# A change to a kernel

A Trainium2 kernel in raw Bass. Each change is traced through the code before it is run; then its result is given, and at the end why.

## The inputs

From the reference program:

~~~python
kernel_name = 'mk_conv_seq_d4_conv_nchw16_8d143f'
~~~

The reference program's inputs, by name, type and shape:

~~~text
x: float32 [8, 16, 512, 512]
L0_conv_w1: float32 [16, 16, 3, 3]
L0_conv_b1: float32 [16]
L0_conv_w2: float32 [16, 16, 3, 3]
L0_conv_b2: float32 [16]
L1_conv_w1: float32 [16, 16, 3, 3]
L1_conv_b1: float32 [16]
L1_conv_w2: float32 [16, 16, 3, 3]
L1_conv_b2: float32 [16]
L3_conv_w1: float32 [16, 16, 3, 3]
L3_conv_b1: float32 [16]
L3_conv_w2: float32 [16, 16, 3, 3]
L3_conv_b2: float32 [16]
~~~

## The kernel

This version passes the check below. Parts that the changes do not touch are left out, as marked.

~~~python
import numpy as np
import concourse.bass as bass
from concourse import mybir
from contextlib import ExitStack
F32 = mybir.dt.float32
F32R = mybir.dt.float32r
I32 = mybir.dt.int32
ALU = mybir.AluOpType
ACT = mybir.ActivationFunctionType
AX = mybir.AxisListType
C, H, W = 16, 512, 512
ROWS = 6
TILES = -(-(H + 1) // ROWS)
PAIR = 2 * C
LEAD = 2
BLK = 8
LOSS_TH = 10.0
FLAT_TH = 1e-6
MAGIC = 1.5 * 2.0**23
# ... lines 20 to 31 left out
def build_phase_a(nc, x, bands_d, bias_d, mask_d, x2, consts, gmax):
    images = x.shape[0]
# ... lines 34 to 36 left out
    XR, YR = 4, 8
    with ExitStack() as ctx:
        def sb(name, shape, dt=F32):
            return ctx.enter_context(nc.sbuf_tensor(name, shape, dt))
        def sem(name):
            return ctx.enter_context(nc.semaphore(name))
# ... lines 43 to 56 left out
        ps = [ctx.enter_context(nc.psum_tensor(f"ps{k}", [128, 2, W], F32)) for k in range(4)]
        params_in = sem("params_in")
        zeroed = sem("zeroed")
# ... lines 60 to 72 left out
        d_ready = sem("d_ready")
        tile_max_ready = sem("tile_max_ready")
        acc_done = sem("acc_done")
        max_ready = sem("max_ready")
        block = ctx.enter_context(nc.Block())
        N_ZERO = 13
        def steps(eng, step):
            for s in range(UA):
                step(s, s, lambda d, r, s=s: (s + d) // r)
            with eng.Fori(0, n_steps // UA - 1) as i:
                for j in range(UA, 2 * UA):
                    step(UA * i + j, j, lambda d, r, j=j: UA // r * i + (j + d) // r)
        @block.sync
        def _(sp):
            sp.dma_start(w_raw[:, :, :, :], bands_d).then_inc(params_in, 16)
            sp.dma_start(bias_t[:, :], bias_d).then_inc(params_in, 16)
            sp.dma_start(mask[:, :, :], mask_d[:, 0:4, 0:n_steps]).then_inc(params_in, 16)
            sp.wait_ge(zeroed, N_ZERO)
            sp.dma_start(x2[0:LEAD * C, :], zeros[0:LEAD * C, :]).then_inc(lead_stored, 16)
            def rows(b, h, k):
                return x[b, :, bass.ds(h, k), :].rearrange("c h w -> h c w")
            def load(n, slot, b, t, edge=None):
                sp.wait_ge(y_main, n + 1)
                top, low = xw[64:128, slot, :], xw[0:64, slot, :]
                if edge == "first":
                    sp.dma_start(top, zeros[64:128, 0:W]).then_inc(x_in[slot], 16)
                else:
                    sp.dma_start(top, rows(b, ROWS * t - 4, 4)).then_inc(x_in[slot], 16)
                if edge == "last":
                    sp.dma_start(xw[32:64, slot, :], zeros[32:64, 0:W]).then_inc(edge_zeroed, 16)
                    sp.wait_ge(edge_zeroed, 16 * (b + 1))
                    sp.dma_start(xw[0:32, slot, :], rows(b, ROWS * t, 2)).then_inc(x_in[slot], 16)
                else:
                    sp.dma_start(low, rows(b, ROWS * t, 4)).then_inc(x_in[slot], 16)
            with sp.Fori(0, images // 2) as u:
                for v in range(2):
                    b, first = 2 * u + v, TILES * v
                    n0 = 2 * TILES * u + first
                    load(n0, first % XR, b, 0, "first")
                    with sp.Fori(0, (TILES - 2) // XR) as i:
                        for j in range(1, XR + 1):
                            load(n0 + (XR * i + j), (first + j) % XR, b, XR * i + j)
                    last = TILES - 1
                    load(n0 + last, (first + last) % XR, b, last, "last")
            for n in range(n_tiles, n_steps + 1):
                load(n, n % XR, 0, 1)
            sp.wait_ge(lead_stored, 16)
        @block.gpsimd
        def _(pool):
            pool.memset(zeros[:, :], 0.0).then_inc(zeroed, 1)
            pool.memset(acc[:, :], 0.0).then_inc(zeroed, 1)
            pool.memset(ow[:, :, :], 0.0).then_inc(zeroed, 1)
            pool.memset(yw[:, :, :], 0.0).then_inc(zeroed, 1)
            pool.memset(hw[1][:, :, :], 0.0).then_inc(zeroed, 1)
            def step(s, at, _):
                if at >= 7:
# ... lines 129 to 135 stand in the diff
            steps(pool, step)
            pool.wait_ge(max_ready, 1)
            pool.partition_all_reduce(gmax[:, 1:2], gmax[:, 0:1], 128, bass.bass_isa.ReduceOp.max) \
                .then_inc(max_ready, 1)
            pool.wait_ge(max_ready, 2)
        @block.tensor
        def _(pe):
            pe.wait_ge(w_split, 2)
            def step(s, at, _):
                for k in range(4):
                    if at < 2 * k:
                        continue
                    n, r = s - 2 * k, (at - 2 * k) % 2
                    pe.wait_ge(lo_ready[k], n + 1)
                    if at - 2 * k >= 2:
                        if k in (0, 2):
                            pe.wait_ge(h_filled[k + 1], 2 * n - 3)
                        else:
                            pe.wait_ge(t_ready[k], n - 1)
                    out = ps[k][:, r, :]
                    for kw in range(3):
                        h, l = hi[k][:, r, kw:kw + W], lo[k][:, r, kw:kw + W]
                        pe.matmul(out, hi_w[:, k, kw, :], h, start=kw == 0, stop=False)
                        pe.matmul(out, hi_w[:, k, kw, :], l, start=False, stop=False)
                        last = pe.matmul(out, lo_w[:, k, kw, :], h, start=False, stop=kw == 2)
                    last.then_inc(conv_done[k], 1)
            steps(pe, step)
        @block.scalar
        def _(act):
            act.wait_ge(params_in, 48)
            nc.scalar.activation(hi_w[:, :, :, :], w_raw[:, :, :, :], ACT.Copy).then_inc(w_split, 1)
            def split_x(n, r, slot, rounds):
                act.wait_ge(x_in[slot], 32 * (rounds + 1))
                nc.scalar.activation(hi[0][:, r, 1:W + 1], xw[:, slot, :], ACT.Copy) \
                    .then_inc(hi_ready[0], 1)
            def relu_rows(k, n, at, s_pair):
                r = at % 2
                m, b = mask[:, k - 1, bass.ds(n, 1)], mbias[:, k - 1, bass.ds(n, 1)]
# ... lines 174 to 178 left out
                nc.scalar.activation(hw[k][:, r, :], ps[k - 1][:, r, :], ACT.Relu, scale=m, bias=b) \
                    .then_inc(h_filled[k], 1)
                if at >= 1:
                    nc.scalar.activation(hw[k][96:128, 1 - r, :], ps[k - 1][0:32, r, :], ACT.Relu,
                                         scale=m[0:32, :], bias=b[0:32, :]).then_inc(h_filled[k], 1)
            def affine_rows(k, n, at):
# ... lines 185 to 191 left out
                nc.scalar.activation(tw[k][:, r, :], ps[k][:, r, :], ACT.Identity,
                                     scale=mask[:, k, bass.ds(n, 1)],
                                     bias=mbias[:, k, bass.ds(n, 1)]).then_inc(t_ready[k], 1)
            act.wait_ge(zeroed, N_ZERO)
            split_x(0, 0, 0, 0)
            def step(s, at, quot):
# ... lines 198 to 203 left out
                if at >= 3:
                    n, r = s - 3, (at - 3) % YR
                    act.wait_ge(y_main, n + 2 + XR)
                    nc.scalar.activation(yw[64:96, r, :], yw[96:128, (r + 1) % YR, :], ACT.Copy) \
# ... lines 208 to 212 left out
                if at >= 7:
                    n = s - 7
                    act.wait_ge(o_ready, n + 1)
                    act.dma_start(x2[bass.ds((ROWS * n + LEAD) * C, ROWS * C), :],
                                  ow[0:96, (at - 7) % 2, :]).then_inc(o_stored[(at - 7) % 2], 16)
            act.wait_ge(w_split, 4)
            steps(act, step)
# ... lines 220 to 222 left out
        @block.vector
        def _(dve):
            for k in range(4):
                nc.vector.memset(hi[k][:, :, :].bitcast(F32), 0.0).then_inc(zeroed, 1)
                nc.vector.memset(lo[k][:, :, :].bitcast(F32), 0.0).then_inc(zeroed, 1)
            dve.wait_ge(params_in, 48)
            dve.wait_ge(w_split, 1)
            nc.vector.tensor_tensor(lo_w[:, :, :, :], w_raw[:, :, :, :],
                                    hi_w[:, :, :, :].bitcast(F32), ALU.subtract).then_inc(w_split, 1)
            for k in range(4):
                last = nc.vector.tensor_scalar(mbias[:, k, :], mask[:, k, :], bias_t[:, k:k + 1], None,
                                               ALU.mult)
                if k % 2:
                    last.then_inc(w_split, 1)
            dve.wait_ge(zeroed, N_ZERO)
            nc.vector.sem_inc(y_main, XR)
            def low_part(k, n, r, window):
                dve.wait_ge(hi_ready[k], n + 1)
                nc.vector.tensor_tensor(lo[k][:, r, 1:W + 1], window,
                                        hi[k][:, r, 1:W + 1].bitcast(F32), ALU.subtract) \
                    .then_inc(lo_ready[k], 1)
            def split(k, n, at, window, filled, count):
                r = at % 2
                dve.wait_ge(filled, count)
# ... lines 247 to 251 left out
            def step(s, at, quot):
# ... lines 253 to 256 left out
                if at >= 2:
                    n, r = s - 2, at % 2
                    dve.wait_ge(t_ready[1], n + 1)
                    nc.vector.tensor_tensor(yw[:, (at - 2) % YR, :], tw[1][:, r, :],
                                            xw[:, (at - 2) % XR, :], ALU.add).then_inc(y_main, 1)
# ... lines 262 to 267 left out
                if at >= 6:
                    n, r = s - 6, at % 2
                    dve.wait_ge(t_ready[3], n + 1)
                    if at >= 8:
                        dve.wait_ge(o_stored[r], 16 * quot(-6, 2))
                        dve.wait_ge(d_ready, n - 1)
                    nc.vector.tensor_tensor(ow[0:96, r, 1:W + 1], tw[3][0:96, r, :],
                                            yw[0:96, (at - 6) % YR, :], ALU.add).then_inc(o_ready, 1)
                if at >= 8:
                    n = s - 8
                    dve.wait_ge(d_ready, n + 1)
                    nc.vector.tensor_reduce(tile_max[0:96, at % UA:at % UA + 1], dw[0:96, at % 2, :],
                                            AX.X, ALU.max, apply_absolute_value=True) \
                        .then_inc(tile_max_ready, 1)
                    dve.wait_ge(tile_max_ready, n + 1)
                    a = acc[0:96, at % UA:at % UA + 1]
                    nc.vector.tensor_tensor(a, a, tile_max[0:96, at % UA:at % UA + 1],
                                            ALU.max).then_inc(acc_done, 1)
            steps(dve, step)
            dve.wait_ge(acc_done, n_steps - 8)
            nc.vector.tensor_reduce(gmax[:, 0:1], acc[:, :], AX.X, ALU.max).then_inc(max_ready, 1)
            dve.wait_ge(max_ready, 2)
def build_phase_q(nc, x2, rr, gmax):
    HB = H // BLK
# ... lines 292 to 455 stand in the diff
                    tt(coef[:, a, :, :], coef[:, a, :, :], tmp[:, :, :], ALU.subtract)
                    tt(coef[:, a, :, :], coef[:, a, :, :], over_c(sm(6)), ALU.mult)
                tt(tmp[:, :, :], coef[:, 0, :, :], over_c(s1), ALU.mult)
# ... lines 459 to 493 stand in the diff
    n_steps = steps_b(images)
    hi_w, lo_w, bias_t = consts
    XR = 4
    K0 = len(CONVS_A)
    with ExitStack() as ctx:
        def sb(name, shape, dt=F32):
            return ctx.enter_context(nc.sbuf_tensor(name, shape, dt))
        def sem(name):
            return ctx.enter_context(nc.semaphore(name))
        mask = sb("mask_b", [128, n_steps])
        mbias = sb("mbias_b", [128, n_steps])
        left = sb("left", [128, XR, W])
        fit = sb("fit", [128, XR, W])
        xw = sb("xw_b", [128, XR, W])
        hw = sb("hw_b", [128, 2, W])
        hi = [sb(f"hi_b{k}", [128, 2, W + 2], F32R) for k in range(2)]
        lo = [sb(f"lo_b{k}", [128, 2, W + 2], F32R) for k in range(2)]
        ow = sb("ow_b", [128, 2, W])
        ps = [ctx.enter_context(nc.psum_tensor(f"ps_b{k}", [128, 2, W], F32)) for k in range(2)]
        params_in = sem("params_in_b")
        ready = sem("ready_b")
        tile_in = [sem(f"tile_in{r}") for r in range(XR)]
# ... lines 516 to 522 left out
        block = ctx.enter_context(nc.Block())
        N_READY = 6
        def steps(eng, step):
            for s in range(UB):
                step(s, s, lambda d, r, s=s: (s + d) // r)
            with eng.Fori(0, n_steps // UB - 1) as i:
                for j in range(UB, 2 * UB):
                    step(UB * i + j, j, lambda d, r, j=j: UB // r * i + (j + d) // r)
        @block.sync
        def _(sp):
            sp.dma_start(mask[:, :], mask_d[:, 4, 0:n_steps]).then_inc(params_in, 16)
            def load(n, slot, g, t):
                sp.wait_ge(x_ready, n + 1)
                for buf, src, row, w in ((left, x2, g, W), (fit, rr, t, W)):
                    sp.dma_start(buf[96:128, slot, :], src[bass.ds(ROWS * C * row, PAIR), 0:w]) \
                        .then_inc(tile_in[slot], 16)
                    sp.dma_start(buf[0:96, slot, :], src[bass.ds(ROWS * C * row + PAIR, ROWS * C), 0:w]) \
                        .then_inc(tile_in[slot], 16)
            with sp.Fori(0, images // 2) as u:
                for v in range(2):
                    first = TILES * v
                    n0 = 2 * TILES * u + first
                    with sp.Fori(0, TILES // XR) as i:
                        for j in range(XR):
                            load(n0 + (XR * i + j), (first + j) % XR, n0 + (XR * i + j), XR * i + j)
                    for t in range(TILES // XR * XR, TILES):
                        load(n0 + t, (first + t) % XR, n0 + t, t)
            for n in range(n_tiles, n_steps + 2):
                load(n, n % XR, 0, 0)
        @block.gpsimd
        def _(pool):
            pool.memset(hw[:, :, :], 0.0).then_inc(ready, 1)
            def store(n, r, rounds, b, t, rows):
                pool.wait_ge(o_ready, n + 1)
                pool.dma_start(out[b, :, bass.ds(ROWS * t, rows), :].rearrange("c h w -> h c w"),
                               ow[0:rows * C, r, :]).then_inc(o_stored[r], 16)
            with pool.Fori(0, images) as b:
                with pool.Fori(0, TILES // 2 - 1) as i:
                    for r in range(2):
                        store(TILES * b + (2 * i + r), r, None, b, 2 * i + r, ROWS)
                for r in range(2):
                    t = TILES - 2 + r
                    store(TILES * b + t, r, None, b, t, min(ROWS, H - ROWS * t))
            for r in range(2):
                pool.wait_ge(o_stored[r], 16 * (n_tiles // 2))
        @block.tensor
        def _(pe):
            pe.wait_ge(ready, N_READY)
            def step(s, at, _):
                for k in range(2):
                    if at < 2 * k:
                        continue
                    n, r = s - 2 * k, at % 2
                    pe.wait_ge(lo_ready[k], n + 1)
                    if at - 2 * k >= 2:
                        if k == 0:
                            pe.wait_ge(h_filled, 2 * n - 3)
                        else:
                            pe.wait_ge(o_ready, n - 1)
                    o = ps[k][:, r, :]
                    for kw in range(3):
                        h, l = hi[k][:, r, kw:kw + W], lo[k][:, r, kw:kw + W]
                        pe.matmul(o, hi_w[:, K0 + k, kw, :], h, start=kw == 0, stop=False)
                        pe.matmul(o, hi_w[:, K0 + k, kw, :], l, start=False, stop=False)
                        last = pe.matmul(o, lo_w[:, K0 + k, kw, :], h, start=False, stop=kw == 2)
                    last.then_inc(conv_done[k], 1)
            steps(pe, step)
        @block.scalar
        def _(act):
            act.wait_ge(ready, N_READY)
            def split_x(n, r, slot):
                act.wait_ge(x_ready, n + 1 + XR)
                nc.scalar.activation(hi[0][:, r, 1:W + 1], xw[:, slot, :], ACT.Copy) \
                    .then_inc(hi_ready[0], 1)
            split_x(0, 0, 0)
            def step(s, at, quot):
                if at >= 1:
                    act.wait_ge(conv_done[0], s)
                split_x(s + 1, (at + 1) % 2, (at + 1) % XR)
                r = at % 2
                m, b = mask[:, bass.ds(s, 1)], mbias[:, bass.ds(s, 1)]
                if at >= 1:
                    act.wait_ge(h_filled, 2 * s - 1)
                if at >= 2:
                    act.wait_ge(lo_ready[1], s - 1)
                act.wait_ge(conv_done[0], s + 1)
                nc.scalar.activation(hw[:, r, :], ps[0][:, r, :], ACT.Relu, scale=m, bias=b) \
                    .then_inc(h_filled, 1)
                if at >= 1:
                    nc.scalar.activation(hw[96:128, 1 - r, :], ps[0][0:32, r, :], ACT.Relu,
                                         scale=m[0:32, :], bias=b[0:32, :]).then_inc(h_filled, 1)
            steps(act, step)
        @block.vector
        def _(dve):
            for k in range(2):
                nc.vector.memset(hi[k][:, :, :].bitcast(F32), 0.0).then_inc(ready, 1)
                nc.vector.memset(lo[k][:, :, :].bitcast(F32), 0.0).then_inc(ready, 1)
            dve.wait_ge(params_in, 16)
            nc.vector.tensor_scalar(mbias[:, :], mask[:, :], bias_t[:, K0:K0 + 1], None, ALU.mult) \
                .then_inc(ready, 1)
            dve.wait_ge(ready, N_READY)
            nc.vector.sem_inc(x_ready, XR)
            def layer_input(n, slot, rounds):
                dve.wait_ge(tile_in[slot], 64 * (rounds + 1))
                nc.vector.tensor_tensor(xw[:, slot, :], fit[:, slot, :], left[:, slot, :], ALU.add) \
                    .then_inc(x_ready, 1)
            def low_part(k, n, r, window):
                dve.wait_ge(hi_ready[k], n + 1)
                nc.vector.tensor_tensor(lo[k][:, r, 1:W + 1], window,
                                        hi[k][:, r, 1:W + 1].bitcast(F32), ALU.subtract) \
# ... lines 633 to 636 left out
            def step(s, at, quot):
                low_part(0, s + 1, (at + 1) % 2, xw[:, (at + 1) % XR, :])
                if at >= 1:
                    n, r = s - 1, (at - 1) % 2
                    dve.wait_ge(h_filled, 2 * n + 3)
                    if at >= 3:
                        dve.wait_ge(conv_done[1], n - 1)
                    nc.vector.tensor_copy(hi[1][:, r, 1:W + 1], hw[:, r, :]).then_inc(hi_ready[1], 1)
                    low_part(1, n, r, hw[:, r, :])
                if at >= 2:
                    n, r = s - 2, at % 2
                    dve.wait_ge(conv_done[1], n + 1)
                    if at >= 4:
                        dve.wait_ge(o_stored[r], 16 * quot(-2, 2))
                    nc.vector.scalar_tensor_tensor(ow[0:96, r, :], ps[1][0:96, r, :],
                                                   bias_t[0:96, K0 + 1:K0 + 2],
                                                   xw[0:96, (at - 2) % XR, :], ALU.add, ALU.add) \
                        .then_inc(o_ready, 1)
                    dve.wait_ge(o_ready, s - 1)
                layer_input(s + 2, (at + 2) % XR, quot(2, XR))
            steps(dve, step)
def build(nc, x, bands_d, bias_d, mask_d, out):
    images = x.shape[0]
    x2 = nc.dram_tensor("layer1_rows", [(LEAD + ROWS * (steps_a(images) - 7)) * C, W + 1], F32).ap()
    rr = nc.dram_tensor("layer2_rows", [(LEAD + ROWS * TILES) * C, W], F32).ap()
    with ExitStack() as ctx:
        hi_w = ctx.enter_context(nc.sbuf_tensor("hi_w", [128, N_CONV, 3, 128], F32R))
        lo_w = ctx.enter_context(nc.sbuf_tensor("lo_w", [128, N_CONV, 3, 128], F32R))
        bias_t = ctx.enter_context(nc.sbuf_tensor("bias_t", [128, N_CONV], F32))
        gmax = ctx.enter_context(nc.sbuf_tensor("gmax", [128, 2], F32))
        consts = (hi_w, lo_w, bias_t)
        build_phase_a(nc, x, bands_d, bias_d, mask_d, x2, consts, gmax)
        build_phase_q(nc, x2, rr, gmax)
        build_phase_b(nc, x2, rr, mask_d, out, consts)
def lay_out_bands(ws):
    bands = np.zeros((128, N_CONV, 3, 128), ws[0].dtype)
    for k, (w, (src, dst)) in enumerate(zip(ws, CONVS_A + CONVS_B)):
        for out_row in range(ROWS):
            for kh in range(3):
                row = out_row + kh
                p = PAIR * src[row // 2] + C * (row % 2)
                m = PAIR * dst[out_row // 2] + C * (out_row % 2)
# ... lines 679 to 682 left out
    for k, (b, (_, dst)) in enumerate(zip(bs, CONVS_A + CONVS_B)):
# ... lines 684 to 690 left out
    for k, (_, dst) in enumerate(CONVS_A + CONVS_B[:1]):
# ... lines 692 to 713 left out
~~~

## The check

Each version is built for the chip and then run in the instruction-level simulator with its race detector on. The run must end, and the outputs must be finite and agree with the reference within bounds. A version can fail by a data race, a semaphore race, a deadlock, NaN or inf, wrong values, a read of memory that it has not written, or a refusal by the build. The simulator fills memory that was never written with NaN and refuses most reads of bytes that still belong to an earlier tile.

## Change 1, to the kernel above

~~~diff
--- before.py
+++ after.py
@@ -129,7 +129,7 @@
                     n = s - 7
                     pool.wait_ge(o_ready, n + 1)
                     if at >= 8:
-                        pool.wait_ge(tile_max_ready, n - 1)
+                        pool.wait_ge(tile_max_ready, n)
                     r = (at - 7) % 2
                     pool.tensor_tensor(dw[0:96, r, :], ow[0:96, r, 1:W + 1], ow[0:96, r, 0:W],
                                        ALU.subtract).then_inc(d_ready, 1)
@@ -292,164 +292,261 @@
     HALF = W // 2
     WC = 32
     NB = WC // BLK
+    CB = C * NB
     NCH = HALF // WC
     RC = BLK * C
+    NPX = float(BLK * BLK)
     with ExitStack() as ctx:
         def sb(name, shape, dt=F32):
             return ctx.enter_context(nc.sbuf_tensor(name, shape, dt))
         def sem(name):
             return ctx.enter_context(nc.semaphore(name))
         xc = sb("xc", [128, RC, WC + 1])
-        d = sb("d", [128, RC, WC])
-        ta = sb("ta", [128, RC, WC])
-        tb = sb("tb", [128, RC, WC])
-        part = sb("part", [128, BLK, C * NB])
+        raw = sb("raw", [128, RC, WC])
+        d = sb("d", [128, 2, RC, WC], F32R)
+        prod = [sb(f"prod{a}", [128, RC, WC]) for a in range(2)]
+        fit = sb("fit_q", [128, 2, RC, WC])
+        miss = sb("miss", [128, RC, WC])
         mom = sb("mom", [128, 3, C, NB])
-        edge = sb("edge", [128, 2, BLK, 2 * NB])
+        ends = sb("ends", [128, 2, BLK, 2 * NB])
         ext = sb("ext", [128, 2, 2, NB])
+        flat = sb("flat", [128, 2, NB])
         coef = sb("coef", [128, 3, C, NB])
         cen = sb("cen", [128, 2, C, NB])
         tmp = sb("tmp", [128, C, NB])
         loss = sb("loss", [128, C, NB])
         keep = sb("keep", [128, C, NB])
-        small = sb("small", [128, 16, NB])
+        small = sb("small", [128, 8, NB])
         q = sb("q", [128, 8])
         zq = sb("zq", [128, W])
-        scales = sem("scales")
+        ident = sb("ident", [128, 128])
+        ident_r = sb("ident_r", [128, 128], F32R)
+        sums = [ctx.enter_context(nc.psum_tensor(f"sum{k}", [128, BLK, CB], F32)) for k in range(4)]
+        ready = sem("ready_q")
         chain = sem("chain")
         chunk_in = sem("chunk_in")
-        xc_free = sem("xc_free")
-        result = sem("result")
-        r_stored = sem("r_stored")
+        raw_ready = sem("raw_ready")
+        scaled = sem("scaled")
+        d_ready = sem("d_ready_q")
+        prod_ready = sem("prod_ready")
+        summed = sem("summed")
+        fit_ready = sem("fit_ready")
+        fit_scaled = sem("fit_scaled")
+        fit_rounded = sem("fit_rounded")
+        miss_ready = sem("miss_ready")
+        squared = sem("squared")
+        loss_summed = sem("loss_summed")
+        kept = sem("kept")
+        r_stored = [sem(f"r_stored{r}") for r in range(2)]
         pads = sem("pads")
-        zeroed = sem("zeroed_q")
-        sq_in, sq_out = sem("sq_in"), sem("sq_out")
         block = ctx.enter_context(nc.Block())
+        lsb, inv, magic, magic_lsb = q[:, 1:2], q[:, 2:3], q[:, 4:5], q[:, 5:6]
+        N_READY = 10
+        def chunks(eng, step):
+            step(0, 0, "first")
+            with eng.Fori(0, NCH // 2 - 1) as i:
+                for r in (1, 0):
+                    step(2 * i + 2 - r, r, None)
+            step(NCH - 1, 1, "last")
         @block.gpsimd
         def _(pool):
-            pool.memset(zq[:, :], 0.0).then_inc(zeroed, 1)
+            pool.memset(zq[:, :], 0.0).then_inc(ready, 1)
+            pool.memset(ident[:, :], 0.0).then_inc(ready, 1)
+            pool.wait_ge(ready, N_READY - 2)
+            pool.affine_select(out=ident[:, :], in_=ident[:, :], compare_op=ALU.not_equal, fill=1.0,
+                               base=0, pattern=[[-1, 128]], channel_multiplier=1).then_inc(ready, 1)
+            def step(n, r, edge):
+                pool.wait_ge(chunk_in, 32 * n + 32)
+                if edge != "first":
+                    pool.wait_ge(d_ready, n)
+                pool.tensor_tensor(raw[:, :, :], xc[:, :, 1:WC + 1], xc[:, :, 0:WC], ALU.subtract) \
+                    .then_inc(raw_ready, 1)
+            chunks(pool, step)
         @block.sync
         def _(sp):
-            sp.wait_ge(zeroed, 1)
+            sp.wait_ge(ready, N_READY)
             sp.dma_start(rr[0:LEAD * C, :], zq[0:LEAD * C, :]).then_inc(pads, 16)
             tail = (LEAD + H) * C
             sp.dma_start(rr[tail:tail + (TILES * ROWS - H) * C, :], zq[0:(TILES * ROWS - H) * C, :]) \
                 .then_inc(pads, 16)
             src = x2[LEAD * C:(LEAD + H) * C, :].rearrange("(hb rc) w -> hb rc w", rc=RC)
             dst = rr[LEAD * C:(LEAD + H) * C, :].rearrange("(hb rc) w -> hb rc w", rc=RC)
-            with sp.Fori(0, NCH) as i:
-                sp.wait_ge(xc_free, i + 1)
+            def load(n):
                 for half in range(2):
                     sp.dma_start(xc[HB * half:HB * (half + 1), :, :],
-                                 src[:, :, bass.ds(WC * i + HALF * half, WC + 1)]).then_inc(chunk_in, 16)
-                sp.wait_ge(result, i + 1)
+                                 src[:, :, bass.ds(WC * n + HALF * half, WC + 1)]).then_inc(chunk_in, 16)
+            load(0)
+            def step(n, r, edge):
+                if edge != "last":
+                    sp.wait_ge(raw_ready, n + 1)
+                    load(n + 1)
+                sp.wait_ge(kept, n + 1)
                 for half in range(2):
-                    sp.dma_start(dst[:, :, bass.ds(WC * i + HALF * half, WC)],
-                                 d[HB * half:HB * (half + 1), :, :]).then_inc(r_stored, 16)
-            sp.wait_ge(r_stored, 32 * NCH)
+                    sp.dma_start(dst[:, :, bass.ds(WC * n + HALF * half, WC)],
+                                 fit[HB * half:HB * (half + 1), r, :, :]).then_inc(r_stored[r], 16)
+            chunks(sp, step)
+            for r in range(2):
+                sp.wait_ge(r_stored[r], 32 * (NCH // 2 + r))
             sp.wait_ge(pads, 32)
         @block.scalar
         def _(act):
-            with act.Fori(0, NCH) as i:
-                act.wait_ge(sq_in, i + 1)
-                nc.scalar.activation(tb[:, :, :], tb[:, :, :], ACT.Square).then_inc(sq_out, 1)
+            def affine(t, s, b):
+                return nc.scalar.activation(t, t, ACT.Identity, scale=s, bias=b)
+            def scale_raw(n):
+                act.wait_ge(raw_ready, n + 1)
+                affine(raw[:, :, :], inv, magic).then_inc(scaled, 1)
+            def quantise_raw(n, r, later):
+                act.wait_ge(scaled, n + 1)
+                if later:
+                    act.wait_ge(kept, n - 1)
+                nc.scalar.activation(d[:, r, :, :], raw[:, :, :], ACT.Identity, scale=lsb,
+                                     bias=magic_lsb).then_inc(d_ready, 1)
+            act.wait_ge(ready, N_READY - 1)
+            nc.scalar.activation(ident_r[:, :], ident[:, :], ACT.Copy).then_inc(ready, 1)
+            scale_raw(0)
+            quantise_raw(0, 0, False)
+            def square(n):
+                act.wait_ge(miss_ready, n + 1)
+                nc.scalar.activation(miss[:, :, :], miss[:, :, :], ACT.Square).then_inc(squared, 1)
+            def step(n, r, edge):
+                if edge != "last":
+                    scale_raw(n + 1)
+                if edge != "first":
+                    square(n - 1)
+                if edge != "last":
+                    quantise_raw(n + 1, 1 - r, edge is None)
+                act.wait_ge(fit_ready, n + 1)
+                affine(fit[:, r, :, :], inv, magic).then_inc(fit_scaled, 1)
+                act.wait_ge(fit_scaled, n + 1)
+                affine(fit[:, r, :, :], lsb, magic_lsb).then_inc(fit_rounded, 1)
+            chunks(act, step)
+            square(NCH - 1)
+        @block.tensor
+        def _(pe):
+            pe.wait_ge(ready, N_READY)
+            def columns(out, t, unit):
+                cells = t.rearrange("p rc (b k) -> p (rc b) k", k=BLK)
+                for k in range(BLK):
+                    last = pe.matmul(out[:, :, :].rearrange("p r n -> p (r n)"), unit, cells[:, :, k],
+                                     start=k == 0, stop=k == BLK - 1)
+                return last
+            def sum_loss(n):
+                pe.wait_ge(squared, n + 1)
+                columns(sums[3], miss[:, :, :], ident[:, :]).then_inc(loss_summed, 1)
+            def step(n, r, edge):
+                if edge != "first":
+                    pe.wait_ge(fit_ready, n)
+                pe.wait_ge(d_ready, n + 1)
+                columns(sums[2], d[:, r, :, :], ident_r[:, :]).then_inc(summed, 1)
+                for a in range(2):
+                    pe.wait_ge(prod_ready, 2 * n + 1 + a)
+                    columns(sums[a], prod[a][:, :, :], ident[:, :]).then_inc(summed, 1)
+                if edge != "first":
+                    sum_loss(n - 1)
+            chunks(pe, step)
+            sum_loss(NCH - 1)
         @block.vector
         def _(dve):
             v = nc.vector
-            lsb, inv = q[:, 1:2], q[:, 2:3]
-            v.tensor_scalar(q[:, 0:1], gmax[:, 1:2], float(2.0**0.5), None, ALU.mult).then_inc(scales, 1)
-            dve.wait_ge(scales, 1)
+            v.tensor_scalar(q[:, 0:1], gmax[:, 1:2], float(2.0**0.5), None, ALU.mult).then_inc(ready, 1)
+            v.memset(magic, MAGIC).then_inc(ready, 1)
+            dve.wait_ge(ready, 4)
             v.tensor_scalar(q[:, 3:4].bitcast(I32), q[:, 0:1].bitcast(I32), 0x7F800000, None,
-                            ALU.bitwise_and).then_inc(scales, 1)
-            dve.wait_ge(scales, 2)
-            v.tensor_scalar(lsb, q[:, 3:4], 2.0**-6, None, ALU.mult).then_inc(scales, 1)
-            dve.wait_ge(scales, 3)
-            v.reciprocal(inv, lsb).then_inc(scales, 1)
-            dve.wait_ge(scales, 4)
-            v.sem_inc(xc_free, 1)
+                            ALU.bitwise_and).then_inc(ready, 1)
+            dve.wait_ge(ready, 5)
+            v.tensor_scalar(lsb, q[:, 3:4], 2.0**-6, None, ALU.mult).then_inc(ready, 1)
+            dve.wait_ge(ready, 6)
+            v.reciprocal(inv, lsb).then_inc(ready, 1)
+            v.tensor_scalar(magic_lsb, lsb, -MAGIC, None, ALU.mult).then_inc(ready, 1)
+            dve.wait_ge(ready, N_READY)
             def by_block(t):
-                t = t.rearrange("p c b -> p (c b)")
-                return t.rearrange("p (o n k) -> p o n k", o=1, k=1).broadcast_to([128, BLK, C * NB, BLK])
+                t = t.rearrange("p c b -> p (c b)").rearrange("p (o n k) -> p o n k", o=1, k=1)
+                return t.broadcast_to([128, BLK, CB, BLK])
             def cells(t):
                 return t.rearrange("p (r c) (b k) -> p r (c b) k", c=C, k=BLK)
-            def channel(t, c):
-                one = t.rearrange("p (r c) w -> p r c w", c=C)[:, :, c:c + 1, :]
-                return one.broadcast_to([128, BLK, C, WC])
             def rows(t):
                 return t.rearrange("p (r c) w -> p r c w", c=C)
             def over_c(t):
                 return t.broadcast_to([128, C, NB])
-            def chunk(i, count):
-                def then(ins):
-                    count[0] += 1
-                    ins.then_inc(chain, 1)
-                    dve.wait_ge(chain, count[0])
-                def tt(out, a, b, op):
-                    then(v.tensor_tensor(out, a, b, op))
-                def ts(out, a, s1, s2, op0, op1=None):
-                    if op1 is None:
-                        then(v.tensor_scalar(out, a, s1, None, op0))
-                    else:
-                        then(v.tensor_scalar(out, a, s1, s2, op0, op1))
-                def quantise(t, scratch):
-                    ts(scratch, t, inv, MAGIC, ALU.mult, ALU.add)
-                    ts(t, scratch, MAGIC, lsb, ALU.subtract, ALU.mult)
-                def block_sum(out, t):
-                    then(v.tensor_reduce(part[:, :, :], cells(t), AX.X, ALU.add))
-                    then(v.tensor_reduce(out.rearrange("p c b -> p (c b)"),
-                                         part[:, :, :].rearrange("p r n -> p n r"), AX.X, ALU.add))
-                D, A, B = d[:, :, :], ta[:, :, :], tb[:, :, :]
-                dve.wait_ge(chunk_in, 32 * i + 32)
-                dve.wait_ge(r_stored, 32 * i)
-                tt(D, xc[:, :, 1:WC + 1], xc[:, :, 0:WC], ALU.subtract)
-                v.sem_inc(xc_free, 1)
-                quantise(D, A)
+            count = [0]
+            def then(ins):
+                count[0] += 1
+                ins.then_inc(chain, 1)
+                dve.wait_ge(chain, count[0])
+            def tt(out, a, b, op):
+                then(v.tensor_tensor(out, a, b, op))
+            def ts(out, a, s1, op0, s2=None, op1=None):
+                if op1 is None:
+                    then(v.tensor_scalar(out, a, s1, None, op0))
+                else:
+                    then(v.tensor_scalar(out, a, s1, s2, op0, op1))
+            def sm(k):
+                return small[:, k:k + 1, :]
+            def products(n, r, later):
+                if later:
+                    dve.wait_ge(fit_ready, n)
+                dve.wait_ge(d_ready, n + 1)
+                D = rows(d[:, r, :, :].bitcast(F32))
                 for a in range(2):
-                    tt(rows(A), rows(D), channel(D, a), ALU.mult)
-                    block_sum(mom[:, a, :, :], A)
-                block_sum(mom[:, 2, :, :], D)
+                    v.tensor_tensor(rows(prod[a][:, :, :]), D,
+                                    D[:, :, a:a + 1, :].broadcast_to([128, BLK, C, WC]), ALU.mult) \
+                        .then_inc(prod_ready, 1)
+            def misses(n, r):
+                dve.wait_ge(fit_rounded, n + 1)
+                v.tensor_tensor(miss[:, :, :], d[:, r, :, :].bitcast(F32), fit[:, r, :, :],
+                                ALU.subtract).then_inc(miss_ready, 1)
+            def flatness(r):
+                base = rows(d[:, r, :, :].bitcast(F32))[:, :, 0:2, :] \
+                    .rearrange("p r c (b k) -> p r (c b) k", k=BLK)
                 for m, op in enumerate((ALU.max, ALU.min)):
-                    then(v.tensor_reduce(
-                        edge[:, m, :, :],
-                        rows(D)[:, :, 0:2, :].rearrange("p r c (b k) -> p r (c b) k", k=BLK), AX.X, op))
-                    then(v.tensor_reduce(ext[:, m, :, :].rearrange("p c b -> p (c b)"),
-                                         edge[:, m, :, :].rearrange("p r n -> p n r"), AX.X, op))
-                def sm(k):
-                    return small[:, k:k + 1, :]
+                    v.tensor_reduce(ends[:, m, :, :], base, AX.X, op).then_inc(chain, 1)
+                count[0] += 2
+                dve.wait_ge(chain, count[0])
+                for m, op in enumerate((ALU.max, ALU.min)):
+                    v.tensor_reduce(ext[:, m, :, :].rearrange("p c b -> p (c b)"),
+                                    ends[:, m, :, :].rearrange("p r n -> p n r"), AX.X, op) \
+                        .then_inc(chain, 1)
+                count[0] += 2
+                dve.wait_ge(chain, count[0])
                 tt(small[:, 0:2, :], ext[:, 0, :, :], ext[:, 1, :, :], ALU.subtract)
-                ts(small[:, 0:2, :], small[:, 0:2, :], FLAT_TH, None, ALU.is_lt)
-                tt(sm(0), sm(0), sm(1), ALU.mult)
-                ts(sm(0), sm(0), -1.0, 1.0, ALU.mult, ALU.add)
+                ts(small[:, 0:2, :], small[:, 0:2, :], FLAT_TH, ALU.is_lt)
+                tt(flat[:, r:r + 1, :], sm(0), sm(1), ALU.mult)
+            def coefficients(n, r):
+                dve.wait_ge(summed, 3 * n + 3)
+                for a in range(3):
+                    v.tensor_reduce(mom[:, a, :, :].rearrange("p c b -> p (c b)"),
+                                    sums[a][:, :, :].rearrange("p r n -> p n r"), AX.X, ALU.add) \
+                        .then_inc(chain, 1)
+                count[0] += 3
+                dve.wait_ge(chain, count[0])
                 s11, s12, s22 = mom[:, 0, 0:1, :], mom[:, 0, 1:2, :], mom[:, 1, 1:2, :]
                 s1, s2 = mom[:, 2, 0:1, :], mom[:, 2, 1:2, :]
-                n = float(BLK * BLK)
                 tt(sm(1), s11, s22, ALU.mult)
-                ts(sm(1), sm(1), n, None, ALU.mult)
+                ts(sm(1), sm(1), NPX, ALU.mult)
                 for x_, y_, z_, op in ((s12, s2, s1, ALU.add), (s1, s12, s2, ALU.add),
                                        (s1, s22, s1, ALU.subtract), (s11, s2, s2, ALU.subtract)):
                     tt(sm(2), x_, y_, ALU.mult)
                     tt(sm(2), sm(2), z_, ALU.mult)
                     tt(sm(1), sm(1), sm(2), op)
                 tt(sm(2), s12, s12, ALU.mult)
-                ts(sm(2), sm(2), n, None, ALU.mult)
+                ts(sm(2), sm(2), NPX, ALU.mult)
                 tt(sm(1), sm(1), sm(2), ALU.subtract)
-                ts(sm(1), sm(1), 0.0, None, ALU.is_equal)
+                ts(sm(1), sm(1), 0.0, ALU.is_equal)
                 for k, (x_, y_, s_) in enumerate(((s1, s1, s11), (s1, s2, s12), (s2, s2, s22))):
                     tt(sm(3 + k), x_, y_, ALU.mult)
-                    ts(sm(3 + k), sm(3 + k), -1.0 / n, None, ALU.mult)
-                    tt(sm(3 + k), sm(3 + k), s_, ALU.add)
+                    then(v.scalar_tensor_tensor(sm(3 + k), sm(3 + k), -1.0 / NPX, s_, ALU.mult, ALU.add))
                 c11, c12, c22 = sm(3), sm(4), sm(5)
                 tt(sm(6), c11, c22, ALU.mult)
                 tt(sm(7), c12, c12, ALU.mult)
                 tt(sm(6), sm(6), sm(7), ALU.subtract)
-                ts(sm(7), sm(6), 0.0, None, ALU.is_equal)
+                ts(sm(7), sm(6), 0.0, ALU.is_equal)
                 tt(sm(6), sm(6), sm(7), ALU.add)
                 then(v.reciprocal(sm(6), sm(6)))
                 g3 = mom[:, 2, :, :]
                 for a, s_ in enumerate((s1, s2)):
                     tt(tmp[:, :, :], g3, over_c(s_), ALU.mult)
-                    ts(tmp[:, :, :], tmp[:, :, :], -1.0 / n, None, ALU.mult)
-                    tt(cen[:, a, :, :], mom[:, a, :, :], tmp[:, :, :], ALU.add)
+                    then(v.scalar_tensor_tensor(cen[:, a, :, :], tmp[:, :, :], -1.0 / NPX,
+                                                mom[:, a, :, :], ALU.mult, ALU.add))
                 for a, own in enumerate((c22, c11)):
                     tt(coef[:, a, :, :], cen[:, a, :, :], over_c(own), ALU.mult)
                     tt(tmp[:, :, :], cen[:, 1 - a, :, :], over_c(c12), ALU.mult)
@@ -459,35 +556,55 @@
                 tt(coef[:, 2, :, :], g3, tmp[:, :, :], ALU.subtract)
                 tt(tmp[:, :, :], coef[:, 1, :, :], over_c(s2), ALU.mult)
                 tt(coef[:, 2, :, :], coef[:, 2, :, :], tmp[:, :, :], ALU.subtract)
-                ts(coef[:, 2, :, :], coef[:, 2, :, :], 1.0 / n, None, ALU.mult)
-                tt(keep[:, :, :], mom[:, 0, :, :], mom[:, 0, :, :], ALU.is_equal)
+                ts(coef[:, 2, :, :], coef[:, 2, :, :], 1.0 / NPX, ALU.mult)
+                tt(keep[:, :, :], mom[:, 2, :, :], mom[:, 2, :, :], ALU.is_equal)
                 tt(keep[:, :, :], keep[:, :, :], over_c(sm(1)), ALU.mult)
                 for a in range(3):
                     then(v.copy_predicated(coef[:, a, :, :], keep[:, :, :].bitcast(I32), mom[:, a, :, :]))
-                base_times(then, A, D, 0)
-                base_times(then, B, D, 1)
-                tt(A, A, B, ALU.add)
-                tt(cells(A), cells(A), by_block(coef[:, 2, :, :]), ALU.add)
-                quantise(A, B)
-                tt(B, D, A, ALU.subtract)
-                v.sem_inc(sq_in, 1)
-                dve.wait_ge(sq_out, i + 1)
-                block_sum(loss[:, :, :], B)
-                ts(loss[:, :, :], loss[:, :, :], LOSS_TH, None, ALU.is_le)
-                tt(keep[:, :, :], loss[:, :, :], over_c(sm(0)), ALU.mult)
-                then(v.copy_predicated(cells(D), by_block(keep[:, :, :].bitcast(I32)), cells(A)))
-                v.sem_inc(result, 1)
-            def base_times(then, out, D, a):
-                for r in range(BLK):
-                    shape = [128, C, NB, BLK]
-                    base = rows(D)[:, r, a:a + 1, :].rearrange("p c (b k) -> p c b k", k=BLK)
-                    o = rows(out)[:, r, :, :].rearrange("p c (b k) -> p c b k", k=BLK)
-                    p = coef[:, a, :, :].rearrange("p c (b k) -> p c b k", k=1)
-                    ins = v.tensor_tensor(o, base.broadcast_to(shape), p.broadcast_to(shape), ALU.mult)
-                then(ins)
-            with dve.Fori(0, NCH) as i:
-                chunk(i, [0])
+            def select(n, r):
+                dve.wait_ge(loss_summed, n + 1)
+                then(v.tensor_reduce(loss[:, :, :].rearrange("p c b -> p (c b)"),
+                                     sums[3][:, :, :].rearrange("p r n -> p n r"), AX.X, ALU.add))
+                ts(loss[:, :, :], loss[:, :, :], LOSS_TH, ALU.is_le)
+                ts(loss[:, :, :], loss[:, :, :], -1.0, ALU.mult, 1.0, ALU.add)
+                tt(loss[:, :, :], loss[:, :, :], over_c(flat[:, r:r + 1, :]), ALU.max)
+                v.copy_predicated(cells(fit[:, r, :, :]), by_block(loss[:, :, :].bitcast(I32)),
+                                  cells(d[:, r, :, :].bitcast(F32))).then_inc(kept, 1)
+                dve.wait_ge(kept, n + 1)
+            def fits(n, r, later):
+                if later:
+                    dve.wait_ge(r_stored[r], 16 * (n + r))
+                D = rows(d[:, r, :, :].bitcast(F32))
+                for out, a in ((fit[:, r, :, :], 0), (prod[0][:, :, :], 1)):
+                    for k in range(BLK):
+                        shape = [128, C, NB, BLK]
+                        base = D[:, k, a:a + 1, :].rearrange("p c (b k) -> p c b k", k=BLK)
+                        o = rows(out)[:, k, :, :].rearrange("p c (b k) -> p c b k", k=BLK)
+                        p = coef[:, a, :, :].rearrange("p c (b k) -> p c b k", k=1)
+                        v.tensor_tensor(o, base.broadcast_to(shape), p.broadcast_to(shape), ALU.mult) \
+                            .then_inc(chain, 1)
+                count[0] += 2 * BLK
+                dve.wait_ge(chain, count[0])
+                f = fit[:, r, :, :]
+                tt(f, f, prod[0][:, :, :], ALU.add)
+                v.tensor_tensor(cells(f), cells(f), by_block(coef[:, 2, :, :]), ALU.add) \
+                    .then_inc(fit_ready, 1)
+            def step(n, r, edge):
+                count[0] = 0
+                products(n, r, edge != "first")
+                if edge != "first":
+                    misses(n - 1, 1 - r)
+                flatness(r)
+                coefficients(n, r)
+                if edge != "first":
+                    select(n - 1, 1 - r)
+                fits(n, r, edge != "first")
                 dve.sem_clear(chain)
+            v.sem_inc(r_stored[1], 32)
+            chunks(dve, step)
+            count[0] = 0
+            misses(NCH - 1, 1)
+            select(NCH - 1, 1)
 def build_phase_b(nc, x2, rr, mask_d, out, consts):
     images = out.shape[0]
     n_tiles = images * TILES
~~~

### Trace

1. The hunks in order.
 - Pool, phase A: the wait on `tile_max_ready` before writing `dw` goes from `n - 1` to `n`.
 - Phase q buffers: `raw`, `d` (two slots, F32R), `prod` x2, `fit` (two slots), `miss`, `ends`, `flat`, `ident`, `ident_r`, and four PSUM tensors `sum0..3`. The new semaphores are `ready_q`, `raw_ready`, `scaled`, `d_ready_q`, `prod_ready`, `summed`, `fit_*`, `miss_ready`, `squared`, `loss_summed`, `kept`, `r_stored0/1`. `small` shrinks to 8 rows.
 - `chunks`: first step, looped pairs, last step, for all five engines.
 - Pool: identity and raw difference. SP: prefetch `load(n + 1)` and store of `fit`. ACT: quantising and squaring. PE: column sums. DVE: split into `products`, `misses`, `flatness`, `coefficients`, `select`, `fits`.
 - Later hunk: `keep` from `mom[:, 2]`, `select` inverted, two-slot `fits`, epilogue.

2. Phase A wait. Could Pool and DVE now block each other? Pool at n needs `o_ready` n+1 (DVE step n+6) and `tile_max_ready` n, which is the reduce of tile n-1 at DVE step n+7. That DVE step first writes `ow` for n+1, needing `d_ready` >= n, then its reduce needs `d_ready` n. Pool's subtracts 0..n-1 supply both. At n = 1, DVE step 8 needs `d_ready` 1, given by Pool's n = 0. At the end, Pool's n = n_steps-8 needs n_steps-8 reduces, and DVE does exactly indices 0..n_steps-9. The wait is only stricter, and it is met.

3. Space. Per partition, `xc` is 128*33*4 = 16896. `raw` and `miss` are 16384 each; `d`, the two `prod` together, and `fit` are 32768 each. That sums to 147968, plus roughly 7 KB of small tiles and the weights held outside. With six convolutions (inferred from K0 = 4 plus 2; the constant itself is in left-out lines) the weights are 18432, total near 173 KB, well under the roughly 208 KiB the Trainium skill gives as usable on its SBUF page. Each `sum` is 8*64*4 = 2048 bytes, one bank, four banks in all.

4. `ready_q` counts. Pool gives 2 memsets and 1 select, ACT gives 1, DVE gives 6: ten in all. DVE's `wait_ge(ready, 4)` needs Pool's two and its own two, as Pool's third needs 8. Waits 5 and 6 then name one DVE increment each, and Pool's 8 is 2 + 6. `affine_select` makes 9, ACT waits 9 and makes 10. Each value can be reached by one set of increments only, and nobody waits before giving what others need.

5. Arithmetic. `inv` and `lsb` are powers of two, so `raw*inv + MAGIC` followed by `*lsb - MAGIC*lsb` gives the same rounding as the old pair. `d` holds small integers times `lsb`, so an F32R write should lose nothing. The cell view has 128*4 = 512 moving columns of stride 8, in the order (r, c, b), which matches `[BLK, CB]`.

6. `chunks`. `NCH` = 256/32 = 8. First n = 0, r = 0. The loop runs i = 0..2 with r = 1 giving n = 2i+1 and r = 0 giving n = 2i+2, so 1..6. Last is n = 7, r = 1. Slot and parity agree.

7. The loading chain, by hand. SP issues `load(0)`. SP step 0: `sp.wait_ge(raw_ready, n + 1)` needs 1, then `load(1)`, then `sp.wait_ge(kept, n + 1)` needs 1, then the store. SP step 1: `raw_ready` 2, then `load(2)`. Thus `load(2)` stands behind `kept` >= 1 on SP's own stream.
 Pool: n = 0 needs `chunk_in` 32. n = 1 needs 64 and `d_ready` 1. n = 2 needs 96, which only `load(2)` can give.

8. ACT by hand. The prologue does `scale_raw(0)` and `quantise_raw(0)`, so `d_ready` is 1. Step 0 does `scale_raw(1)` on `raw_ready` 2, which Pool n = 1 gives from `load(1)`. It then does `quantise_raw(1, 1, False)`, with no `kept` wait, then waits `fit_ready` 1. DVE step 0 gives that after `summed` 3, which PE step 0 gives from `d_ready` 1 and `prod_ready` 1 and 2. ACT finishes `fit_rounded` 1. Everything up to here runs.
 ACT step 1 begins with `scale_raw(n + 1)` = `scale_raw(2)`, whose `act.wait_ge(raw_ready, n + 1)` needs 3. Only afterwards comes `square(n - 1)` = `square(0)`.

9. Who gives `kept` 1? Does any seed exist, like `v.sem_inc(r_stored[1], 32)`? There is none for `kept`. Its only increment is the `copy_predicated` in `select`. DVE step 1 calls `select(0, 0)`, which begins with `dve.wait_ge(loss_summed, n + 1)`, needing 1. `loss_summed` comes only from PE's `sum_loss(0)` in PE step 1, which has `pe.wait_ge(squared, n + 1)`, needing 1. `squared` comes only from ACT's `square(0)`.
 The cycle is therefore: ACT `scale_raw(2)` waits for Pool raw 2; Pool waits for `load(2)`; SP waits for `kept` 1; DVE `select(0)` waits for `loss_summed` 1; PE waits for `squared` 1; ACT reaches `square(0)` only after `scale_raw(2)`. Each engine has its own in-order stream, so no later instruction can step round its wait.

10. Could an index be off by one so the cycle opens? `load(n + 1)` in step 1 is chunk 2, `chunk_in` by then is 64, and Pool's third raw needs 32*2 + 32 = 96. `raw_ready` stops at 2. The indices agree, and the cycle stays closed.

11. Remaining places. `r_stored[1]` is seeded with 32: n = 1 needs 16*2 = 32, n = 2 slot 0 needs 32 from store 0, n = 3 needs 64. The final waits are 128 and 160, consistent. `raw` is reused by Pool after `d_ready` n. `prod[0]` is rewritten by `fits` only after `summed` 3n+3. `sum3` is read by `select` before the next `sum_loss`, which waits through `fit_ready`, `fit_rounded` and the miss of the next step. `chain` is incremented, waited on and cleared on DVE alone, with every count awaited before the clear. None of these shows a fault met before step 1.

12. Forecast: the one fault found is certain on every schedule. All five engines should stop in phase q at chunk step 1, with `raw_ready` at 2 and `kept` at 0, so a deadlock is expected. A build refusal over the strided F32R operand is possible but nothing printed supports it.

Verdict before the run: it deadlocks (chance of passing: 3 in 100).

### Result

The version deadlocked.

~~~text
DeadlockException: Deadlock detected!
simulate(): machine quiescent with 43 timeline(s) still parked — deadlock:
  core 0 I-2317: parked on SemWait { wait: SyncWait { sync_type: semaphore, id: 136, ant_name: Some("chunk_in"), wait_mode: sem_ge_reg, wait_value: None, wait_reg: Some("Pool_tmp_2314") }, receive_overhead_ns: 8 }
  core 0 I-2335: parked on SemWait { wait: SyncWait { sync_type: semaphore, id: 148, ant_name: Some("kept"), wait_mode: sem_ge_imm, wait_value: Some(1), wait_reg: None }, receive_overhead_ns: 0 }
  core 0 I-2434: parked on SemWait { wait: SyncWait { sync_type: semaphore, id: 137, ant_name: Some("raw_ready"), wait_mode: sem_ge_reg, wait_value: None, wait_reg: Some("Activation_tmp_2431") }, receive_overhead_ns: 8 }
  core 0 I-2547: parked on SemWait { wait: SyncWait { sync_type: semaphore, id: 146, ant_name: Some("squared"), wait_mode: sem_ge_reg, wait_value: None, wait_reg: Some("PE_tmp_2508") }, receive_overhead_ns: 29 }
[cut]
~~~

## Trying a fix

Step 9 of the trace found this cycle. The message shows `kept` parked at immediate 1, with `chunk_in`, `raw_ready` and `squared` at register values; its other lines are cut. Putting `square(n - 1)` before `scale_raw(n + 1)` removes the ACT link and keeps every buffer's guard.

~~~diff
--- before.py
+++ after.py
@@ -410,8 +410,8 @@
                 nc.scalar.activation(miss[:, :, :], miss[:, :, :], ACT.Square).then_inc(squared, 1)
             def step(n, r, edge):
+                if edge != "first":
+                    square(n - 1)
                 if edge != "last":
                     scale_raw(n + 1)
-                if edge != "first":
-                    square(n - 1)
                 if edge != "last":
                     quantise_raw(n + 1, 1 - r, edge is None)
~~~

In step 1 `square(0)` needs only `miss_ready` 1, which DVE gives from `fit_rounded` 1 and `d_ready` 2, both earned in step 0. Then `squared`, `loss_summed` and `kept` reach 1, SP issues `load(2)`, and `scale_raw(2)` can run. Later steps repeat this, and no count or space changes. What remains is a fault hidden beyond step 1, such as a race or a wrong value from the new sums; the waits recounted show none. Chance of passing: 85 in 100.

The patched version passed the check.

The run confirms that reordering the ACT stream ends the deadlock and that no later fault showed in the check; the patched version was not run on a chip. It cures the fault and adds no wait. It gives up scaling chunk n + 1 ahead of squaring chunk n - 1. SP still issues `load(n + 1)` only after `kept` n, so storing chunk n - 1 behind that load is another place to mend.

## Why change 1 failed

The deciding rule comes from the code: each engine meets its waits in written order, so a cycle of waits opens only where a stream does the work that others need before it waits for theirs, or where an increment comes from outside the cycle; here none did. Before the change ACT in phase q only squared, on `sq_in`, and SP's load of a chunk waited for `xc_free`, which DVE raised once before its loop and then in each chunk right after its read of `xc`, so no stream held a later chunk's wait ahead of an earlier chunk's work. A chip would hang too; the Trainium skill's page on debugging hangs lists unsatisfiable semaphore waits as a cause.

The trace in hindsight. The forecast was right, by the true cause. Step 9 decided it, on the hand counts of steps 7 and 8. A false statement stands in step 12: "All five engines should stop in phase q at chunk step 1". SP stops in step 0, as the immediate value 1 on `kept` shows, and Pool stops in step 2, where it needs `chunk_in` 96; ACT, PE and DVE are in step 1. Step 3 inferred the convolution count, as it says, since the constant stands in left-out lines. Phase q was reached, so the stricter phase A wait did not block, and the build accepted the strided F32R operand that step 12 left open. The patched version passed with the waits of step 11 unchanged.

To carry over. When a serial chunk loop is turned into a software pipeline over several engines, follow one chunk's result back through every stream and check that no prefetch of a later chunk stands behind a wait that needs that result while another engine must consume the prefetch before it does its own work for that result.
